# Thinning of semaphore waits and register loads in the expert pipeline

A Trainium2 kernel in raw Bass, reviewed for correctness before it was run.

## The reference

~~~python
import numpy as np
import jax
import jax.numpy as jnp
def _softmax(x, axis=-1):
    return jax.nn.softmax(x, axis=axis)
def _gelu(x):
    return jax.nn.gelu(x, approximate=True)
def _silu(x):
    return jax.nn.silu(x)
def _sigmoid(x):
    return jax.nn.sigmoid(x)
def _layernorm(x, axis=-1, eps=1e-05):
    m = jnp.mean(x, axis=axis, keepdims=True)
    v = jnp.var(x, axis=axis, keepdims=True)
    return (x - m) / jnp.sqrt(v + eps)
def _scatter_add(tgt, idx, src, axis=0):
    return tgt.at[idx].add(src)
def _segment_sum(src, seg, n):
    return jax.ops.segment_sum(src, seg, n)
kernel_name = 'mk_hybrid_d1_jaxref_r8_04bc92'
def setup_inputs(seed: int=0):
    np.random.seed(seed)
    _w = jnp.asarray
    def _L0_attn_a_setup():
        import jax, jax.numpy as jnp
        import numpy as np
        from jax import lax
        def _phi(x):
            return jax.nn.elu(x) + 1.0
        key = jax.random.key(seed)
        ks = jax.random.split(key, 5)
        B, T, D, H = (8, 512, 128, 64)
        x = jax.random.normal(ks[0], (B, T, D), dtype=jnp.float32)
        W_q = jax.random.normal(ks[1], (D, H), dtype=jnp.float32) * (1.0 / np.sqrt(D))
        W_k = jax.random.normal(ks[2], (D, H), dtype=jnp.float32) * (1.0 / np.sqrt(D))
        W_v = jax.random.normal(ks[3], (D, H), dtype=jnp.float32) * (1.0 / np.sqrt(D))
        W_o = jax.random.normal(ks[4], (H, D), dtype=jnp.float32) * (1.0 / np.sqrt(H))
        return {'x': x, 'W_q': W_q, 'W_k': W_k, 'W_v': W_v, 'W_o': W_o}
    _L0_attn_a_in = _L0_attn_a_setup()
    def _L0_attn_b_setup():
        import jax, jax.numpy as jnp
        import numpy as np
        from jax import lax
        B, S, H = (8, 512, 128)
        key = jax.random.key(seed)
        ks = jax.random.split(key, 9)
        x = jax.random.normal(ks[0], (B, S, H), dtype=jnp.float32)
        time_decay = jax.random.normal(ks[1], (H,), dtype=jnp.float32) * 0.01
        time_mix_k = jnp.ones((H,), dtype=jnp.float32) * 0.5
        time_mix_v = jnp.ones((H,), dtype=jnp.float32) * 0.5
        time_mix_r = jnp.ones((H,), dtype=jnp.float32) * 0.5
        sc = 1.0 / np.sqrt(H)
        Wk = jax.random.uniform(ks[2], (H, H), jnp.float32, -sc, sc)
        Wv = jax.random.uniform(ks[3], (H, H), jnp.float32, -sc, sc)
        Wr = jax.random.uniform(ks[4], (H, H), jnp.float32, -sc, sc)
        Wo = jax.random.uniform(ks[5], (H, H), jnp.float32, -sc, sc)
        return {'x': x, 'time_decay': time_decay, 'time_mix_k': time_mix_k, 'time_mix_v': time_mix_v, 'time_mix_r': time_mix_r, 'Wk': Wk, 'Wv': Wv, 'Wr': Wr, 'Wo': Wo}
    _L0_attn_b_in = _L0_attn_b_setup()
    def _L0_ffn_setup():
        import jax, jax.numpy as jnp
        import numpy as np
        D_MODEL = 128
        D_FF = 512
        N_EXPERTS = 8
        INIT_SCALE = 0.1
        def _trunc_normal(key, shape, std):
            return std * jax.random.truncated_normal(key, -2.0, 2.0, shape, dtype=jnp.float32)
        key = jax.random.key(seed)
        ks = jax.random.split(key, 5)
        x = jax.random.normal(ks[0], (4, 128, D_MODEL), dtype=jnp.float32)
        router_W = _trunc_normal(ks[1], (D_MODEL, N_EXPERTS), INIT_SCALE / np.sqrt(D_MODEL))
        router_b = jnp.zeros((N_EXPERTS,), dtype=jnp.float32)
        W1 = _trunc_normal(ks[2], (N_EXPERTS, D_MODEL, D_FF), INIT_SCALE / np.sqrt(D_MODEL))
        b1 = jnp.zeros((N_EXPERTS, D_FF), dtype=jnp.float32)
        W2 = _trunc_normal(ks[3], (N_EXPERTS, D_FF, D_MODEL), INIT_SCALE / np.sqrt(D_FF))
        b2 = jnp.zeros((N_EXPERTS, D_MODEL), dtype=jnp.float32)
        return {'x': x, 'router_W': router_W, 'router_b': router_b, 'W1': W1, 'b1': b1, 'W2': W2, 'b2': b2}
    _L0_ffn_in = _L0_ffn_setup()
    _d = {'L0_attn_a_x': _L0_attn_a_in['x'], 'L0_attn_a_W_q': _L0_attn_a_in['W_q'], 'L0_attn_a_W_k': _L0_attn_a_in['W_k'], 'L0_attn_a_W_v': _L0_attn_a_in['W_v'], 'L0_attn_a_W_o': _L0_attn_a_in['W_o'], 'L0_attn_b_time_decay': _L0_attn_b_in['time_decay'], 'L0_attn_b_time_mix_k': _L0_attn_b_in['time_mix_k'], 'L0_attn_b_time_mix_v': _L0_attn_b_in['time_mix_v'], 'L0_attn_b_time_mix_r': _L0_attn_b_in['time_mix_r'], 'L0_attn_b_Wk': _L0_attn_b_in['Wk'], 'L0_attn_b_Wv': _L0_attn_b_in['Wv'], 'L0_attn_b_Wr': _L0_attn_b_in['Wr'], 'L0_attn_b_Wo': _L0_attn_b_in['Wo'], 'L0_ffn_router_W': _L0_ffn_in['router_W'], 'L0_ffn_router_b': _L0_ffn_in['router_b'], 'L0_ffn_W1': _L0_ffn_in['W1'], 'L0_ffn_b1': _L0_ffn_in['b1'], 'L0_ffn_W2': _L0_ffn_in['W2'], 'L0_ffn_b2': _L0_ffn_in['b2']}
    _x0 = _d['L0_attn_a_x']
    _d['L0_attn_a_x'] = jax.random.normal(jax.random.fold_in(jax.random.key(seed), 1), (4, 1024, 128), dtype=_x0.dtype)
    del _x0
    return _d
def reference(L0_attn_a_x, L0_attn_a_W_q, L0_attn_a_W_k, L0_attn_a_W_v, L0_attn_a_W_o, L0_attn_b_time_decay, L0_attn_b_time_mix_k, L0_attn_b_time_mix_v, L0_attn_b_time_mix_r, L0_attn_b_Wk, L0_attn_b_Wv, L0_attn_b_Wr, L0_attn_b_Wo, L0_ffn_router_W, L0_ffn_router_b, L0_ffn_W1, L0_ffn_b1, L0_ffn_W2, L0_ffn_b2):
    def _L0_attn_a_ref(x, W_q, W_k, W_v, W_o):
        import jax, jax.numpy as jnp
        import numpy as np
        from jax import lax
        def _phi(x):
            return jax.nn.elu(x) + 1.0
        B, T, D = x.shape
        H = W_q.shape[1]
        q = _phi(jnp.einsum('btd,dh->bth', x, W_q))
        k = _phi(jnp.einsum('btd,dh->bth', x, W_k))
        v = jnp.einsum('btd,dh->bth', x, W_v)
        qT = jnp.swapaxes(q, 0, 1)
        kT = jnp.swapaxes(k, 0, 1)
        vT = jnp.swapaxes(v, 0, 1)
        S0 = jnp.zeros((B, H, H), dtype=x.dtype)
        z0 = jnp.zeros((B, H), dtype=x.dtype)
        def step(carry, inp):
            S, z = carry
            q_t, k_t, v_t = inp
            S = S + k_t[:, :, None] * v_t[:, None, :]
            z = z + k_t
            o_t = jnp.einsum('bij,bj->bi', S, q_t)
            denom = jnp.maximum(jnp.sum(z * q_t, axis=-1, keepdims=True), 1e-06)
            return ((S, z), o_t / denom)
        (_, _), oT = lax.scan(step, (S0, z0), (qT, kT, vT))
        o = jnp.swapaxes(oT, 0, 1)
        return jnp.einsum('bth,hd->btd', o, W_o)
    def _L0_attn_b_ref(x, time_decay, time_mix_k, time_mix_v, time_mix_r, Wk, Wv, Wr, Wo):
        import jax, jax.numpy as jnp
        import numpy as np
        from jax import lax
        B, S, H = (8, 512, 128)
        d = jnp.exp(-jnp.exp(time_decay))
        b, s, h = x.shape
        def step(state, xt):
            new_state = xt + state * d
            return (new_state, state)
        init = jnp.zeros((b, h), dtype=x.dtype)
        _, prev = lax.scan(step, init, jnp.swapaxes(x, 0, 1))
        prev = jnp.swapaxes(prev, 0, 1)
        k_in = x * time_mix_k + prev * (1.0 - time_mix_k)
        v_in = x * time_mix_v + prev * (1.0 - time_mix_v)
        r_in = x * time_mix_r + prev * (1.0 - time_mix_r)
        _k = jnp.einsum('bsh,oh->bso', k_in, Wk)
        v = jnp.einsum('bsh,oh->bso', v_in, Wv)
        r = jax.nn.sigmoid(jnp.einsum('bsh,oh->bso', r_in, Wr))
        out = r * jnp.einsum('bsh,oh->bso', v, Wo)
        return out
    def _L0_ffn_ref(x, router_W, router_b, W1, b1, W2, b2):
        import jax, jax.numpy as jnp
        import numpy as np
        D_MODEL = 128
        D_FF = 512
        N_EXPERTS = 8
        INIT_SCALE = 0.1
        def _trunc_normal(key, shape, std):
            return std * jax.random.truncated_normal(key, -2.0, 2.0, shape, dtype=jnp.float32)
        logits = jnp.einsum('bsd,de->bse', x.astype(jnp.float32), router_W) + router_b
        probs = jax.nn.softmax(logits, axis=-1)
        top1 = jnp.argmax(probs, axis=-1)
        mask = jax.nn.one_hot(top1, N_EXPERTS, dtype=x.dtype)
        gates = mask * probs.astype(x.dtype)
        h = jax.nn.relu(jnp.einsum('bsd,edf->besf', x, W1) + b1[:, None, :])
        y = jnp.einsum('besf,efd->besd', h, W2) + b2[:, None, :]
        out = jnp.einsum('bse,besd->bsd', gates, y)
        return out
    x = L0_attn_a_x
    x = x + _L0_attn_a_ref(_layernorm(x, axis=-1), L0_attn_a_W_q, L0_attn_a_W_k, L0_attn_a_W_v, L0_attn_a_W_o)
    x = x + _L0_ffn_ref(_layernorm(x, axis=-1), L0_ffn_router_W, L0_ffn_router_b, L0_ffn_W1, L0_ffn_b1, L0_ffn_W2, L0_ffn_b2)
    x = x + _L0_attn_b_ref(_layernorm(x, axis=-1), L0_attn_b_time_decay, L0_attn_b_time_mix_k, L0_attn_b_time_mix_v, L0_attn_b_time_mix_r, L0_attn_b_Wk, L0_attn_b_Wv, L0_attn_b_Wr, L0_attn_b_Wo)
    x = x + _L0_ffn_ref(_layernorm(x, axis=-1), L0_ffn_router_W, L0_ffn_router_b, L0_ffn_W1, L0_ffn_b1, L0_ffn_W2, L0_ffn_b2)
    return x
_drawn_inputs = setup_inputs
def setup_inputs(seed=0):
    import zlib
    import numpy as np
    out = dict(_drawn_inputs(seed))
    spreads = {'L0_attn_b_time_mix_k': (0.5, 0.2),
     'L0_attn_b_time_mix_v': (0.5, 0.6),
     'L0_attn_b_time_mix_r': (0.5, 0.6),
     'L0_ffn_router_b': (0.0, 0.279),
     'L0_ffn_b1': (0.0, 0.8),
     'L0_ffn_b2': (0.0, 0.276)}
    factors = {'L0_attn_a_W_q': 6.012,
     'L0_attn_a_W_k': 5.62,
     'L0_attn_a_W_v': 3.245,
     'L0_attn_a_W_o': 3.477,
     'L0_attn_b_time_decay': 64.0,
     'L0_ffn_W1': 8.0,
     'L0_ffn_W2': 8.0}
    for name, (base, spread) in spreads.items():
        noise = np.random.default_rng([zlib.crc32(name.encode()), seed]).standard_normal(out[name].shape)
        drawn = base * np.exp(spread * noise) if base else spread * noise
        out[name] = jnp.asarray(drawn.astype(out[name].dtype))
    for name, factor in factors.items():
        out[name] = (out[name] * factor).astype(out[name].dtype)
    return out
~~~

## The kernel before

This version passed the check below.

Parts that the change does not touch are left out, as marked.

~~~python
from contextlib import ExitStack
import concourse.bass as bass
from concourse import mybir
ALU = mybir.AluOpType
ACT = mybir.ActivationFunctionType
F32 = mybir.dt.float32
BF16 = mybir.dt.bfloat16
I32 = mybir.dt.int32
AX_X = mybir.AxisListType.X
P = 128
GT = 4
EPS = 1e-5
ROUND = 16582912.0
NB = 3
ND = 16
NW = 4
RW = 132
RSTD = P
MEAN = P + 1
GATE = P + 2
IDC = P + 3
NOWHERE = 65536
NORM_BATCHES = [[0], [1], [2, 3], [4, 5], [6, 7]]
MIX_NORM_BATCHES = [[0], [1], [2], [3], [4], [5], [6, 7]]
ROUTE_BATCHES = [[g] for g in range(8)]
STAGES = [(3, 9), (6, 12), (7, 18)]
CHOOSE_AT, COUNT_AT, PLACE_AT, TABLE_AT = 3, 5, 5, 7
TABLE_STEPS = (3, 1, 2)
ALL, WIDE = 9, 13
def after(eng, sem, n):
    if n > 0:
        eng.wait_ge(sem, n)
def batch_of(batches, g):
    return next(b for b, groups in enumerate(batches) if g in groups)
def batch_ending(batches, g):
    return next((b for b, groups in enumerate(batches) if groups[-1] == g), None)
def hybrid_block(nc, x, w_q, w_k, w_v, w_o, time_decay, mix_v, mix_r, rw_v, rw_r, rw_o,
                 router_w, router_b, w1b, w2, b2, out):
    B, T, D = x.shape
    H = w_q.shape[1]
    E, _, W1C = w1b.shape
    DF = w2.shape[1]
    assert D == P and 2 * H == P
    TOK = B * T
    NT = TOK // P
    NG = NT // GT
    assert T // P // GT == 2
    assert NORM_BATCHES[-1][-1] == ROUTE_BATCHES[-1][-1] == NG - 1
    C = DF // P
    ST = NT + E - 1
    GW = GT * P
    YC = P + 1 + E
    VC = H + E
    KC = VC + H
    LASTB = len(ROUTE_BATCHES) - 1
    LASTG = NG - 1
# ... lines 57 to 60 left out
    CAP = TOK + P
    CAPT = CAP // P
    SPARE = E - 1
    SR = E * CAP + SPARE * P
    x_tok = x.rearrange("b t d -> (b t) d")
    out_tok = out.rearrange("b t d -> (b t) d")
    sorted_rows = [nc.dram_tensor(f"sorted{l}", [SR, RW], F32).ap() for l in range(2)]
    sorted_tiles = [a.rearrange("(n p) w -> n p w", p=P) for a in sorted_rows]
    x_mid = nc.dram_tensor("x_mid", [TOK, D], F32).ap()
    x_src = [x_tok, x_mid]
    x_new = [x_mid, out_tok]
    with ExitStack() as ctx:
        def sb(name, shape, dt=F32):
            return ctx.enter_context(nc.sbuf_tensor(name, shape, dt))
        def sem(name):
            return ctx.enter_context(nc.semaphore(name))
        def psum(name, shape):
            return ctx.enter_context(nc.psum_tensor(name, shape, F32))
# ... lines 79 to 168 left out
        skip = sb("skip", [1, ST])
        ends = sb("ends", [1, E], I32)
        etab = sb("etab", [1, ST], I32)
        rtab = sb("rtab", [1, ST], I32)
        pad = sb("pad", [P, RW])
        pad16 = sb("pad16", [16, P // 16, RW])
        xs = [sb(f"xs{b}", [P, RW]) for b in range(ND)]
        xsn = [sb(f"xsn{b}", [P, D]) for b in range(NB)]
        xsT = [sb(f"xsT{b}", [P, P]) for b in range(NB)]
        w1all = sb("w1all", [P, E, W1C])
        w1s = [sb(f"w1s{b}", [P, W1C]) for b in range(NW)]
        hT = [sb(f"hT{b}", [P, C, P]) for b in range(NB)]
        ys = [sb(f"ys{b}", [P, D]) for b in range(ND)]
        s_const = sem("s_const")
        s_memset = sem("s_memset")
# ... lines 184 to 194 left out
        BOTH = "st1 rs1 xn xT xTe st2 ve2 rs2 lead oh pos posb place xnew lgs".split()
        AS = {n: sem(f"a_{n}") for n in BOTH + ("qkp vp rel v phi z zq kvT kv scores am upd state o oe y "
                                                "dmax rden lold lnew").split()}
        BS = {n: sem(f"b_{n}") for n in BOTH + "xnd scan mix sig vm x2T x2Te logits lnew".split()}
# ... lines 199 to 201 left out
        s_table = [sem(f"s_table{l}") for l in range(2)]
        s_etab = [sem(f"s_etab{l}") for l in range(2)]
        s_ends = [sem(f"s_ends{l}") for l in range(2)]
        s_gone = [sem(f"s_gone{l}") for l in range(2)]
# ... lines 206 to 208 left out
        s_sent = [[sem(f"s_sent{l}{s}") for s in range(len(STAGES))] for l in range(2)]
        s_xs = [sem(f"s_xs{b}") for b in range(ND)]
        s_w1all = sem("s_w1all")
        s_w1 = sem("s_w1")
        s_sct = [sem(f"s_sct{b}") for b in range(ND)]
        s_xsn = sem("s_xsn")
        s_xsT = sem("s_xsT")
        s_xsTe = sem("s_xsTe")
        s_hA = sem("s_hA")
        s_hD = sem("s_hD")
        s_rA = sem("s_rA")
        s_rD = sem("s_rD")
        s_pre = sem("s_pre")
        s_ye = sem("s_ye")
        s_ys = sem("s_ys")
        def stage_of_batch(b):
            return next(s for s, (last, _) in enumerate(STAGES) if b <= last)
        def stage_slots(s):
            first = sum(n for _, n in STAGES[:s])
            return range(first, first + STAGES[s][1])
        def stage_of_slot(i):
            return next(s for s in range(len(STAGES)) if i in stage_slots(s))
        def rows_of_stage(s):
            return GT * sum(len(groups) for b, groups in enumerate(ROUTE_BATCHES) if stage_of_batch(b) == s)
        def tiles(g):
            return slice(g * GT, (g + 1) * GT)
        def span(groups):
            return slice(groups[0] * GT, (groups[-1] + 1) * GT)
        def val(t):
            return rows[:, t, 0:D]
        def column(c, t):
            return rows[:, t, c:c + 1].rearrange("p t o -> p (t o)")
        def per_tile(a, n):
            return a.unsqueeze(2).to_broadcast([P, n, E])
        def dmas(l, i, nbuf):
            return 16 * (l * len(range(i % nbuf, ST, nbuf)) + i // nbuf + 1)
        def ring_total(l, b, nbuf):
            return 16 * l * len(range(b, ST, nbuf))
        def in_16(a):
            return a.rearrange("(p r) w -> p r w", p=16)
        def on_act(i):
            return C if i < ALL else C // 2 + 1 if i < WIDE else C // 2
        def shared(l, i):
            return l * (ST - ALL) + max(0, i + 1 - ALL)
        def multiplied(eng, l, i):
            if i < 0:
                l, i = l - 1, i + ST
            if l < 0:
                return
            if on_act(i) == C:
                eng.wait_ge(s_hA, l * ST + i + 1)
            else:
                eng.wait_ge(s_hD, shared(l, i))
        def activated(eng, l, i):
            if i < 0:
                l, i = l - 1, i + ST
            if l < 0:
                return
            eng.wait_ge(s_rA, l * ST + i + 1)
            if on_act(i) < C:
                eng.wait_ge(s_rD, shared(l, i))
        def x2_bank(g):
            return bank[1] if g == LASTG else bank[3]
        def fill_rows(eng, l, e):
            r = eng.value_load(ends[0:1, e:e + 1], min_val=0, max_val=E * CAP - P)
            eng.dma_start(in_16(sorted_rows[l][bass.ds(r, P), :]), pad16[:]).then_inc(s_fill[l], 16)
        block = ctx.enter_context(nc.Block())
        @block.sync
        def _(sp):
            def load_x(l, g):
                src = x_src[l].rearrange("(n p) d -> p n d", p=P)
                sp.dma_start(rows[:, tiles(g), 0:D], src[:, tiles(g), :]).then_inc(s_x_in[g], 16)
            def load_xs(l, i):
                after(sp, s_sct[i % ND], dmas(l, i, ND) - 16)
                r = sp.value_load(rtab[0:1, i:i + 1], min_val=0, max_val=SR // P - 1)
                sp.dma_start(xs[i % ND][:], sorted_tiles[l][bass.ds(r, 1)].rearrange("o p w -> (o p) w")
                             ).then_inc(s_xs[i % ND], 16)
            for l in range(2):
                load_x(l, 0)
                load_x(l, 1)
                if l == 0:
                    sp.dma_start(wo_lo[:], w_o).then_inc(s_wo, 16)
                    sp.wait_ge(s_zeroed, 1)
                    sp.dma_start(wox[H:P, 0:D], w_o).then_inc(s_wo, 16)
                    sp.dma_start(rtb[:], router_b.rearrange("(o e) -> o e", o=1).to_broadcast([P, E])
                                 ).then_inc(s_wo, 16)
                for g in range(2, NG):
                    load_x(l, g)
                if l == 0:
                    for dst, src in ((rwo, rw_o), (rwr, rw_r), (rwv, rw_v)):
                        sp.dma_start(dst[:], src).then_inc(s_wmix, 16)
                    for i, v in enumerate((time_decay, mix_v, mix_r)):
                        sp.dma_start(vec[:, i:i + 1], v.rearrange("(h o) -> h o", o=1)).then_inc(s_wmix, 16)
                    sp.dma_start(b2b[:].rearrange("p e d -> p (e d)"),
                                 b2.rearrange("e d -> (e d)").rearrange("(o n) -> o n", o=1).to_broadcast([P, E * D])
                                 ).then_inc(s_w2, 16)
                    for e in range(E):
                        sp.dma_start(w1all[:, e], w1b[e]).then_inc(s_w1all, 16)
                    for e in range(E):
                        sp.dma_start(w2s[:, e], w2[e].rearrange("(c f) d -> f c d", c=C)).then_inc(s_w2, 16)
                    sp.wait_ge(s_pad, 1)
                    for spare_of in range(2):
                        for n in range(SPARE):
                            sp.dma_start(in_16(sorted_rows[spare_of][E * CAP + n * P:E * CAP + (n + 1) * P, :]),
                                         pad16[:]).then_inc(s_spare, 16)
                for s in range(len(STAGES)):
                    if s == len(STAGES) - 1:
                        sp.wait_ge(s_ends[l], 1)
                        for e in range(E):
                            fill_rows(sp, l, e)
                        sp.wait_ge(s_spare, 2 * 16 * SPARE)
                        sp.wait_ge(s_fill[l], 16 * E)
                    sp.wait_ge(s_etab[l], 2 * (s + 1))
                    sp.wait_ge(s_sent[l][s], 16 * (rows_of_stage(s) + (l == 0 and s == 0)))
                    for i in stage_slots(s):
                        load_xs(l, i)
                for b in range(ND):
                    sp.wait_ge(s_sct[b], ring_total(l + 1, b, ND))
        @block.gpsimd
        def _(pool):
# ... lines 329 to 337 left out
            def late_constants():
# ... lines 339 to 350 left out
                nc.gpsimd.iota(rev8[:], pattern=[[-1, E]], base=E, channel_multiplier=0,
                               allow_small_or_imprecise_dtypes=True)
                nc.gpsimd.iota(cap8[:], pattern=[[CAP, E]], base=0, channel_multiplier=0,
                               allow_small_or_imprecise_dtypes=True)
                nc.gpsimd.iota(capt8[:], pattern=[[CAPT, E]], base=0, channel_multiplier=0,
                               allow_small_or_imprecise_dtypes=True)
                for s, (_, slots) in enumerate(STAGES):
                    first = stage_slots(s)[0]
                    nc.gpsimd.iota(slot_i[:, first:first + slots], pattern=[[1, slots]], base=0,
                                   channel_multiplier=0, allow_small_or_imprecise_dtypes=True)
                nc.gpsimd.iota(column(IDC, slice(0, NT)).bitcast(I32), pattern=[[P, NT]], base=0,
                               channel_multiplier=1).then_inc(s_const, 1)
            def scales(S, b):
                groups = (MIX_NORM_BATCHES if S is BS else NORM_BATCHES)[b]
                t = span(groups)
                n = GT * len(groups)
# ... lines 367 to 400 left out
            def send_tile(l, t):
                b = batch_of(ROUTE_BATCHES, t // GT)
                pool.indirect_dma_start(sorted_rows[l], bass.IndirectOffsetOnAxis(ap=place[:, t:t + 1], axis=0),
                                        rows[:, t, :], None).then_inc(s_sent[l][stage_of_batch(b)], 16)
            def send(l, S, g, half=None):
                if half != 1:
                    rows_ready(l, S, g)
                for t in range(g * GT + (GT // 2 if half == 1 else 0), (g + 1) * GT - (GT // 2 if half == 0 else 0)):
                    send_tile(l, t)
            def scatter(l, i):
                b = i % ND
                pool.wait_ge(s_ys, l * ST + i + 1)
                pool.indirect_dma_start(x_new[l], bass.IndirectOffsetOnAxis(ap=xs[b][:, IDC:IDC + 1].bitcast(I32),
                                                                            axis=0),
                                        ys[b][:], None, bounds_check=TOK - 1, oob_is_err=False
                                        ).then_inc(s_sct[b], 16)
            def experts(l):
                row_scales((AS, BS)[l], LASTB)
# ... lines 419 to 465 left out
        def _(act):
# ... lines 467 to 473 left out
            def norm(S, g):
                p = g % 2
                b = batch_of(MIX_NORM_BATCHES if S is BS else NORM_BATCHES, g)
                act.wait_ge(S["rs1"], 3 * b + (2 if S is AS else 3))
                after(act, S["xT"], g - 1)
                for j in range(GT // 2 if S is BS and g == 0 else GT):
                    t = g * GT + j
                    if S is AS:
                        last = nc.scalar.activation(xn[p][:, j], val(t), ACT.Copy, scale=rstd1[:, t:t + 1])
                    else:
                        last = nc.scalar.activation(xn[p][:, j], val(t), ACT.Identity, bias=nmr1[:, t:t + 1],
                                                    scale=rstd1[:, t:t + 1])
# ... lines 486 to 506 left out
                nc.scalar.copy(vT[g % 2][:], bank[2][0:VC, :]).then_inc(AS["v"], 1)
            def evac_kv(g):
                act.wait_ge(AS["kvT"], g + 1)
                after(act, AS["o"], g - 1)
                after(act, AS["lold"], g - 1)
                nc.scalar.copy(kv[g % 2][:, :, VC:KC], bank[1][:, 0:GT * H].rearrange("p (j c) -> p j c", j=GT))
                nc.scalar.copy(kv[g % 2][:, :, 0:VC], bank[3][:, 0:GT * VC].rearrange("p (j c) -> p j c", j=GT)
                               ).then_inc(AS["kv"], 1)
            def evac_o(g):
                act.wait_ge(AS["o"], g + 1)
                after(act, AS["y"], g - 1)
                nc.scalar.copy(op[g % 2][H:P, :], bank[5][H:P, :]).then_inc(AS["oe"], 1)
            def turned_weights():
                act.wait_ge(s_wc_pe, 2)
                nc.scalar.copy(woT[:], bank[3][:, 0:H]).then_inc(s_wc_act, 1)
            def router_weights():
                act.wait_ge(s_wc_pe, 3)
                nc.scalar.copy(wox[H:P, D + 1:YC], bank[3][H:P, H:H + E]).then_inc(s_wc_act, 1)
            def copy_w1(l, i):
                if l == 0 and i == 0:
                    act.wait_ge(s_w1all, 16 * E)
                activated(act, l, i - NW)
                act.wait_ge(s_etab[l], 2 * (stage_of_slot(i) + 1))
                e = act.value_load(etab[0:1, i:i + 1], min_val=0, max_val=E - 1)
                nc.scalar.copy(w1s[i % NW][:], w1all[:, bass.ds(e, 1), :].rearrange("p o f -> p (o f)")).then_inc(s_w1, 1)
            def attn_slot(k):
                if k < NG:
                    phi_parts(k)
                if k - 3 >= 0:
                    lexp(0, AS, k - 3)
                if 0 <= k - 1 < NG:
                    evac_kv(k - 1)
                if k == 0:
                    evac_xT(AS, 1, "vp")
                    turned_weights()
                    evac_v(0)
                    router_weights()
                    norm(AS, 2)
                    return
                if k == NG:
                    evac_o(k - 1)
                    row_veps(AS, k - 2)
                    copy_w1(0, 0)
                    return
                if k + 1 < NG:
# ... lines 552 to 576 left out
                if k + 1 < NG:
                    evac_xT(BS, k + 1, "mix")
                if k + 2 < NG:
                    norm(BS, k + 2)
                if k == 0:
                    gates_of_mix(0)
                if k == LASTG:
                    copy_w1(1, 0)
                    copy_w1(1, 1)
                    evac_x2T(k - 1)
                    lexp(1, BS, k - 2)
                    return
                if k - 1 >= 0:
                    row_veps(BS, k - 1)
                if k - 2 >= 0:
                    lexp(1, BS, k - 2)
                if k - 1 >= 0:
                    evac_x2T(k - 1)
            def experts(l):
                def evac_xs(i):
                    act.wait_ge(s_xsT, l * ST + i + 1)
                    multiplied(act, l, i - NB)
                    nc.scalar.copy(xsT[i % NB][:], bank[0][:, 0:P]).then_inc(s_xsTe, 1)
                def relu(i):
                    act.wait_ge(s_hA, l * ST + i + 1)
                    after(act, s_ye, l * ST + i - NB + 1)
                    for c in range(on_act(i)):
                        last = nc.scalar.activation(hT[i % NB][:, c], bank[2 + i % 2][:, c * P:(c + 1) * P], ACT.Relu,
                                                    bias=w1s[i % NW][:, DF + c:DF + c + 1])
                    last.then_inc(s_rA, 1)
                evac_xs(0)
                if l == 0:
                    copy_w1(0, 1)
                evac_xs(1)
                relu(0)
                if l == 1:
                    evac_x2T(LASTG)
                copy_w1(l, 2)
                for i in range(ST):
                    if i + 2 < ST:
                        evac_xs(i + 2)
                    if i + 1 < ST:
                        relu(i + 1)
                    if i == 0:
                        lexp(l, (AS, BS)[l], LASTB - 1)
                    if i == 1:
                        row_veps((AS, BS)[l], LASTB)
# ... lines 624 to 648 left out
        def _(dve):
            def moments(S, w, g):
# ... lines 651 to 656 left out
                for t in range(g * GT, (g + 1) * GT):
                    to = mv1[:, t] if w == 1 else rows[:, t, MEAN:MEAN + 2]
                    last = nc.vector.bn_aggr(to, stats[:, t])
                last.then_inc(done, 1)
            def first_moments(l, g):
                dve.wait_ge(s_x_in[g], 16 * (l + 1))
                moments((AS, BS)[l], 1, g)
            def choose(l, S, b, half=None):
                t = span(ROUTE_BATCHES[b])
                n = GT * len(ROUTE_BATCHES[b])
                steps = 5 if l == 0 else 4
                done = [steps * b + (3 if l == 0 else 2) * (half == 1)]
                def step(ins):
                    done[0] += 1
                    ins.then_inc(s_route[l], 1)
                    dve.wait_ge(s_route[l], done[0])
                rev = rev8[:].unsqueeze(1).to_broadcast([P, n, E])
                if half != 1:
                    logits_of(l, S, b, t, n, step)
                if half != 0:
                    argmax_of(S, b, t, n, rev, step)
            def logits_of(l, S, b, t, n, step):
# ... lines 679 to 683 left out
                elif b == LASTB:
                    dve.wait_ge(S["lnew"], 1)
                    sums = lnew[:, t]
                else:
                    dve.wait_ge(S["logits"], ROUTE_BATCHES[b][-1] + 1)
                    sums = bank[6][:, 0:n * E].rearrange("p (j e) -> p j e", e=E)
# ... lines 690 to 703 left out
            def placed(l, S, b):
# ... lines 705 to 721 left out
                if b == LASTB:
                    nc.vector.tensor_copy(ends[:], posb[b][0:1, n]).then_inc(s_ends[l], 1)
            outs = pair6[:, :, 0:2 * YC].rearrange("p b (j c) -> p b j c", c=YC)
            def by_bank(a):
# ... lines 726 to 857 left out
            def whole_tiles():
                half = (P - 1) / 2 / P
                for i in range(2):
                    nc.vector.tensor_scalar(whole8[:, i], capt8[:], -1.0, (-half, half)[i], ALU.mult, ALU.add)
            def slot_table(l, s, parts):
                n = [sum(TABLE_STEPS) * s + (0, 2, 5)[s] + sum(TABLE_STEPS[:parts[0]])]
                final = s == len(STAGES) - 1
                b, count = STAGES[s]
                where = stage_slots(s)
                i = slice(where[0], where[0] + count)
                def step(ins):
# ... lines 869 to 873 left out
                if 0 in parts:
# ... lines 875 to 878 left out
                    if s == 0:
                        step(nc.vector.tensor_tensor_scan(cumt[:, s], ones_col[0:1, 0:1].to_broadcast([1, E]),
                                                          ntile[:, s, 1], 0.0, ALU.mult, ALU.add))
                    else:
                        step(nc.vector.tensor_tensor_scan(cumt[:, s], ntile[:, s, 1], gone[:, s, 0:E], 0.0,
                                                          ALU.add, ALU.subtract))
                if 1 in parts:
                    nc.vector.tensor_tensor(past[:, i], slot_i[:, i].unsqueeze(2).to_broadcast([1, count, E]),
                                            per_slot(cumt[:, s]), ALU.is_ge)
                    if s == 0:
                        step(nc.vector.tensor_scalar(jump[:, s], ntile[:, s, 1], -1.0, float(CAPT), ALU.mult, ALU.add))
                    else:
                        step(nc.vector.tensor_tensor(jump[:, s], behind[:, s], ntile[:, s, 1], ALU.subtract))
                    with nc.allow_low_precision(reason="whole numbers below 2**24"):
                        nc.vector.tensor_reduce(etab[:, i], past[:, i, 0:E - 1], AX_X, ALU.add).then_inc(s_etab[l], 1)
                if 2 in parts:
                    step(nc.vector.tensor_tensor(prod[:, i], past[:, i], per_slot(jump[:, s]), ALU.mult))
                    step(nc.vector.tensor_reduce(skip[:, i], prod[:, i], AX_X, ALU.add))
                    nc.vector.scalar_tensor_tensor(out=rtab[:, i], in0=skip[:, i], scalar=gone[:, s, 0:1],
                                                   in1=slot_i[:, i], op0=ALU.add, op1=ALU.add).then_inc(s_etab[l], 1)
                if 3 in parts:
                    step(nc.vector.tensor_scalar(cover[:, s, 1:E + 1], cumt[:, s], float(count), None, ALU.min))
                    if s == 0:
                        step(nc.vector.tensor_tensor(gone[:, 1, 0:E], cover[:, s, 1:E + 1], cover[:, s, 0:E],
                                                     ALU.subtract))
                    else:
                        step(nc.vector.tensor_tensor(taken[:, s], cover[:, s, 1:E + 1], cover[:, s, 0:E], ALU.subtract))
                        step(nc.vector.tensor_tensor(gone[:, s + 1, 0:E], taken[:, s], gone[:, s, 0:E], ALU.add))
                    nc.vector.tensor_scalar(behind[:, s + 1], gone[:, s + 1, 1:E + 1], float(CAPT), None, ALU.add
                                            ).then_inc(s_gone[l], 1)
                    dve.wait_ge(s_gone[l], s + 1)
            def mix_weights(part):
                dve.wait_ge(s_setup_pe, part + 1)
                if part == 0:
                    nc.vector.tensor_copy(rwoT[:], bank[7][:, 0:P]).then_inc(s_setup_dve, 1)
                    nc.vector.tensor_scalar(mix_c[:], vec[:, 1:3], -1.0, 1.0, ALU.mult, ALU.add
                                            ).then_inc(s_setup_dve, 1)
                    return
                dve.wait_ge(s_setup_dve, 2)
                for w in range(2):
                    src = (bank[6][:, 0:P], bank[7][:, P:2 * P])[w]
                    share = (0.5, 1.0)[w]
                    nc.vector.tensor_scalar(wx[:, w], src, vec[:, 1 + w:2 + w], share, ALU.mult, ALU.mult)
                    last = nc.vector.tensor_scalar(wp[:, w], src, mix_c[:, w:w + 1], share, ALU.mult, ALU.mult)
                last.then_inc(s_setup_dve, 1)
            def experts(l):
                def norm_rows(i):
                    b = i % ND
                    dve.wait_ge(s_xs[b], dmas(l, i, ND))
                    after(dve, s_xsT, l * ST + i - NB + 1)
                    nc.vector.tensor_scalar(xsn[i % NB][:], xs[b][:, 0:D], xs[b][:, MEAN:MEAN + 1],
                                            xs[b][:, RSTD:RSTD + 1], ALU.subtract, ALU.mult).then_inc(s_xsn, 1)
                def hidden(i):
                    b = i % ND
                    e = dve.value_load(etab[0:1, i:i + 1], min_val=0, max_val=E - 1)
                    dve.wait_ge(s_xsn, l * ST + i + 1)
                    nc.vector.scalar_tensor_tensor(out=xs[b][:, 0:D],
                                                   in0=b2b[:, bass.ds(e, 1), :].rearrange("p o d -> p (o d)"),
                                                   scalar=xs[b][:, GATE:GATE + 1], in1=xs[b][:, 0:D],
                                                   op0=ALU.mult, op1=ALU.add).then_inc(s_pre, 1)
                    if on_act(i) == C:
                        return
                    dve.wait_ge(s_hD, shared(l, i))
                    after(dve, s_ye, l * ST + i - NB + 1)
                    for c in range(on_act(i), C):
                        f = (c - on_act(i)) * P
                        last = nc.vector.tensor_scalar(hT[i % NB][:, c], bank[4 + i % 2][:, f:f + P],
                                                       w1s[i % NW][:, DF + c:DF + c + 1], 0.0, ALU.add,
                                                       ALU.max)
                    last.then_inc(s_rD, 1)
                def add_y(i):
                    b = i % ND
                    dve.wait_ge(s_ye, l * ST + i + 1)
                    dve.wait_ge(s_pre, l * ST + i + 1)
                    after(dve, s_sct[b], dmas(l, i, ND) - 16)
                    nc.vector.scalar_tensor_tensor(out=ys[b][:], in0=bank[6 + i % 2][:, 0:P],
                                                   scalar=xs[b][:, GATE:GATE + 1], in1=xs[b][:, 0:D],
                                                   op0=ALU.mult, op1=ALU.add).then_inc(s_ys, 1)
                S = (AS, BS)[l]
                final = len(STAGES) - 1
                dve.wait_ge(s_w2, 16 * (1 + E))
                if l == 0:
                    denominators(LASTG)
                    add_attention(LASTG)
                    norm_rows(0)
                else:
                    norm_rows(0)
                    add_mix(LASTG)
                norm_rows(1)
                hidden(0)
                norm_rows(2)
                choose(l, S, LASTB - 1)
                for i in range(ST):
                    if i + 3 < ST:
                        norm_rows(i + 3)
                    if i + 1 < ST:
# ... lines 975 to 1022 left out
        def _(pe):
            def weights():
                pe.wait_ge(s_const, 1)
                pe.wait_ge(s_wattn, 16 * 4)
                nc.tensor.matmul(bank[1][:, 0:3 * H + E], center[:], wraw[:], start=True, stop=True
                                 ).then_inc(s_wc_pe, 1)
            def turn_output_weights():
                pe.wait_ge(s_wo, 16 * 3)
                nc.tensor.transpose(bank[3][:, 0:H], wo_lo[:], ident[0:H, 0:H]).then_inc(s_wc_pe, 1)
            def router_weights():
                pe.wait_ge(s_wc_act, 2)
                nc.tensor.matmul(bank[3][H:P, H:H + E], woT[:], wc[:, 3 * H:3 * H + E], start=True, stop=True
                                 ).then_inc(s_wc_pe, 1)
            def transpose_x(S, g):
# ... lines 1037 to 1172 left out
            def mix_rows(g):
# ... lines 1174 to 1176 left out
                for j in range(GT):
                    nc.tensor.matmul(mix_to(g, j), xnT[p][:, j * P:(j + 1) * P], wx[:].rearrange("p w d -> p (w d)"),
                                     start=(j % 2 == 0), stop=False, skip_group_check=True)
            def mix_scan(g, half):
                pe.wait_ge(BS["scan"], g + 1)
                for j in range(half * GT // 2, (half + 1) * GT // 2):
                    last = nc.tensor.matmul(mix_to(g, j), sc[g % 2][:, j * P:(j + 1) * P],
                                            wp[:].rearrange("p w d -> p (w d)"),
                                            start=False, stop=(j % 2 == 1), skip_group_check=True)
                if half == 1:
                    last.then_inc(BS["mix"], 1)
            def transpose_x2(g):
# ... lines 1189 to 1193 left out
            def logits(g):
                pe.wait_ge(BS["x2Te"], g + 1)
                to = bank[5] if g == LASTG else bank[6]
                if g < LASTG:
                    after(pe, BS["lgs"], g)
                for j in range(GT):
                    last = nc.tensor.matmul(to[:, E * j:E * (j + 1)],
                                            x2T[g % 2][:, j * P:(j + 1) * P], wc[:, 3 * H:3 * H + E],
                                            start=True, stop=True)
                last.then_inc(BS["logits"], 1)
            def mix_slot(k):
# ... lines 1205 to 1212 left out
                if k > 0:
                    mix_rows(k)
                mix_scan(k, 0)
                if 2 <= k < LASTG:
                    count(BS, k - 2, bank[7])
                if 0 <= k - 1:
                    transpose_x2(k - 1)
                mix_scan(k, 1)
                if k == LASTG:
                    count(BS, k - 2, bank[7])
            def setup_transposes():
                pe.wait_ge(s_wmix, 16 * 6)
                nc.tensor.transpose(bank[7][:, 0:P], rwo[:], ident[:])
                nc.tensor.transpose(bank[7][:, P:2 * P], rwr[:], ident[:]).then_inc(s_setup_pe, 1)
            def setup_product():
                pe.wait_ge(s_setup_dve, 1)
                nc.tensor.matmul(bank[6][:, 0:P], rwv[:], rwoT[:], start=True, stop=True).then_inc(s_setup_pe, 1)
            def experts(l):
                S = (AS, BS)[l]
                def turn(i):
                    pe.wait_ge(s_xsn, l * ST + i + 1)
                    after(pe, s_xsTe, l * ST + i)
                    nc.tensor.transpose(bank[0][:, 0:P], xsn[i % NB][:], ident[:]).then_inc(s_xsT, 1)
                def first(i):
                    pe.wait_ge(s_xsTe, l * ST + i + 1)
                    pe.wait_ge(s_w1, l * ST + i + 1)
                    for half, ready, used, n in ((0, s_hA, s_rA, l * ST + i - 1), (1, s_hD, s_rD, shared(l, i - 2))):
                        if half == 1 and on_act(i) == C:
                            continue
                        after(pe, used, n)
                        first_c, n = ((0, on_act(i)), (on_act(i), C - on_act(i)))[half]
                        for c in range(n):
                            f = (first_c + c) * P
                            mm = nc.tensor.matmul(bank[2 + 2 * half + i % 2][:, c * P:(c + 1) * P],
                                                  w1s[i % NW][:, f:f + P], xsT[i % NB][:], start=True, stop=True)
                        mm.then_inc(ready, 1)
                def second(i):
                    pe.wait_ge(s_etab[l], 2 * stage_of_slot(i) + 1)
                    e = pe.value_load(etab[0:1, i:i + 1], min_val=0, max_val=E - 1)
                    activated(pe, l, i)
                    after(pe, s_ys, l * ST + i - 1)
                    for c in range(C):
                        mm = nc.tensor.matmul(bank[6 + i % 2][:, 0:P], hT[i % NB][:, c],
                                              w2s[:, bass.ds(e, 1), c, :].rearrange("p o d -> p (o d)"),
                                              start=(c == 0), stop=(c == C - 1))
                    mm.then_inc(s_ye, 1)
                if l == 0:
                    project_out(LASTG)
                    keep_clock(3)
                turn(0)
                if l == 0:
                    pe.wait_ge(AS["v"], NG)
                    first(0)
                else:
                    pe.wait_ge(BS["vm"], LASTG)
                    first(0)
                turn(1)
                if l == 1:
                    transpose_x2(LASTG)
                for i in range(ST):
                    if i + 1 < ST:
                        if l == 1 and i + 1 == 3:
                            pe.wait_ge(BS["lnew"], 1)
                        first(i + 1)
# ... lines 1277 to 1280 left out
                    if i == 0:
                        if l == 0:
                            pe.wait_ge(AS["xnew"], NG)
                            pe.wait_ge(AS["lnew"], NG)
                        else:
                            pe.wait_ge(BS["lgs"], LASTB)
                    second(i)
# ... lines 1288 to 1312 left out
_INS = ['L0_attn_a_x', 'L0_attn_a_W_q', 'L0_attn_a_W_k', 'L0_attn_a_W_v', 'L0_attn_a_W_o',
# ... lines 1314 to 1316 left out
def kernel(**inputs):
# ... lines 1318 to 1326 left out
    for name in _INS:
        a = _np.ascontiguousarray(inputs[name])
        arrays[f"in_{name}"] = a
        args.append(nc.dram_tensor(f"in_{name}", a.shape, _mybir.dt.from_np(a.dtype), kind="ExternalInput").ap())
    out = nc.dram_tensor("out", inputs['L0_attn_a_x'].shape, _mybir.dt.float32, kind="ExternalOutput").ap()
# ... lines 1332 to 1335 left out
~~~

## The change

The expert loop spends sequencer time on waits that other waits already imply and on checked register loads. The change drops waits on `s_w1`, `s_ye`, `s_hA`, `s_hD`, `s_rA`, `s_rD`, `s_xsn`, `s_xsTe`, `s_ys`, `s_xsT`, `s_pre` and `s_sct` where a later instruction of an in-order engine already carries the ordering. Table entries are read through a leaner `entry` helper, and `s_etab` is awaited only at the slot that opens a stage. In `second`, the wait for the VectorE share of the hidden layer moves inside the chunk loop, so the chunks made by ScalarE can be multiplied earlier.

~~~diff
--- before.py
+++ after.py
@@ -249,29 +249,18 @@
         def on_act(i):
             return C if i < ALL else C // 2 + 1 if i < WIDE else C // 2
         def shared(l, i):
             return l * (ST - ALL) + max(0, i + 1 - ALL)
-        def multiplied(eng, l, i):
-            if i < 0:
-                l, i = l - 1, i + ST
-            if l < 0:
-                return
-            if on_act(i) == C:
-                eng.wait_ge(s_hA, l * ST + i + 1)
-            else:
-                eng.wait_ge(s_hD, shared(l, i))
-        def activated(eng, l, i):
-            if i < 0:
-                l, i = l - 1, i + ST
-            if l < 0:
-                return
-            eng.wait_ge(s_rA, l * ST + i + 1)
-            if on_act(i) < C:
-                eng.wait_ge(s_rD, shared(l, i))
+        def entry(eng, name, table, i, last):
+            r = eng.alloc_register(name)
+            eng.reg_load(r, table[0:1, i:i + 1])
+            return eng.snap(r, donate=True, min_val=0, max_val=last)
+        def opens_stage(i):
+            return i == stage_slots(stage_of_slot(i))[0]
         def x2_bank(g):
             return bank[1] if g == LASTG else bank[3]
         def fill_rows(eng, l, e):
-            r = eng.value_load(ends[0:1, e:e + 1], min_val=0, max_val=E * CAP - P)
+            r = entry(eng, f"end_{l}_{e}", ends, e, E * CAP - P)
             eng.dma_start(in_16(sorted_rows[l][bass.ds(r, P), :]), pad16[:]).then_inc(s_fill[l], 16)
         block = ctx.enter_context(nc.Block())
         @block.sync
         def _(sp):
@@ -279,9 +268,9 @@
                 src = x_src[l].rearrange("(n p) d -> p n d", p=P)
                 sp.dma_start(rows[:, tiles(g), 0:D], src[:, tiles(g), :]).then_inc(s_x_in[g], 16)
             def load_xs(l, i):
                 after(sp, s_sct[i % ND], dmas(l, i, ND) - 16)
-                r = sp.value_load(rtab[0:1, i:i + 1], min_val=0, max_val=SR // P - 1)
+                r = entry(sp, f"tile_{l}_{i}", rtab, i, SR // P - 1)
                 sp.dma_start(xs[i % ND][:], sorted_tiles[l][bass.ds(r, 1)].rearrange("o p w -> (o p) w")
                              ).then_inc(s_xs[i % ND], 16)
             for l in range(2):
                 load_x(l, 0)
@@ -524,11 +513,11 @@
                 nc.scalar.copy(wox[H:P, D + 1:YC], bank[3][H:P, H:H + E]).then_inc(s_wc_act, 1)
             def copy_w1(l, i):
                 if l == 0 and i == 0:
                     act.wait_ge(s_w1all, 16 * E)
-                activated(act, l, i - NW)
-                act.wait_ge(s_etab[l], 2 * (stage_of_slot(i) + 1))
-                e = act.value_load(etab[0:1, i:i + 1], min_val=0, max_val=E - 1)
+                if opens_stage(i):
+                    act.wait_ge(s_etab[l], 2 * stage_of_slot(i) + 1)
+                e = entry(act, f"w1_{l}_{i}", etab, i, E - 1)
                 nc.scalar.copy(w1s[i % NW][:], w1all[:, bass.ds(e, 1), :].rearrange("p o f -> p (o f)")).then_inc(s_w1, 1)
             def attn_slot(k):
                 if k < NG:
                     phi_parts(k)
@@ -594,13 +583,11 @@
                     evac_x2T(k - 1)
             def experts(l):
                 def evac_xs(i):
                     act.wait_ge(s_xsT, l * ST + i + 1)
-                    multiplied(act, l, i - NB)
                     nc.scalar.copy(xsT[i % NB][:], bank[0][:, 0:P]).then_inc(s_xsTe, 1)
                 def relu(i):
                     act.wait_ge(s_hA, l * ST + i + 1)
-                    after(act, s_ye, l * ST + i - NB + 1)
                     for c in range(on_act(i)):
                         last = nc.scalar.activation(hT[i % NB][:, c], bank[2 + i % 2][:, c * P:(c + 1) * P], ACT.Relu,
                                                     bias=w1s[i % NW][:, DF + c:DF + c + 1])
                     last.then_inc(s_rA, 1)
@@ -924,23 +911,26 @@
             def experts(l):
                 def norm_rows(i):
                     b = i % ND
                     dve.wait_ge(s_xs[b], dmas(l, i, ND))
-                    after(dve, s_xsT, l * ST + i - NB + 1)
+                    if i == NB:
+                        dve.wait_ge(s_xsT, l * ST + 1)
                     nc.vector.tensor_scalar(xsn[i % NB][:], xs[b][:, 0:D], xs[b][:, MEAN:MEAN + 1],
                                             xs[b][:, RSTD:RSTD + 1], ALU.subtract, ALU.mult).then_inc(s_xsn, 1)
                 def hidden(i):
                     b = i % ND
-                    e = dve.value_load(etab[0:1, i:i + 1], min_val=0, max_val=E - 1)
-                    dve.wait_ge(s_xsn, l * ST + i + 1)
+                    e = entry(dve, f"b2_{l}_{i}", etab, i, E - 1)
+                    if i == 0:
+                        dve.wait_ge(s_xsn, l * ST + 1)
+                    else:
+                        dve.wait_ge(s_pre, l * ST + i)
                     nc.vector.scalar_tensor_tensor(out=xs[b][:, 0:D],
                                                    in0=b2b[:, bass.ds(e, 1), :].rearrange("p o d -> p (o d)"),
                                                    scalar=xs[b][:, GATE:GATE + 1], in1=xs[b][:, 0:D],
                                                    op0=ALU.mult, op1=ALU.add).then_inc(s_pre, 1)
                     if on_act(i) == C:
                         return
                     dve.wait_ge(s_hD, shared(l, i))
-                    after(dve, s_ye, l * ST + i - NB + 1)
                     for c in range(on_act(i), C):
                         f = (c - on_act(i)) * P
                         last = nc.vector.tensor_scalar(hT[i % NB][:, c], bank[4 + i % 2][:, f:f + P],
                                                        w1s[i % NW][:, DF + c:DF + c + 1], 0.0, ALU.add,
@@ -948,10 +938,10 @@
                     last.then_inc(s_rD, 1)
                 def add_y(i):
                     b = i % ND
                     dve.wait_ge(s_ye, l * ST + i + 1)
-                    dve.wait_ge(s_pre, l * ST + i + 1)
-                    after(dve, s_sct[b], dmas(l, i, ND) - 16)
+                    if i == ST - 1:
+                        dve.wait_ge(s_pre, l * ST + i + 1)
                     nc.vector.scalar_tensor_tensor(out=ys[b][:], in0=bank[6 + i % 2][:, 0:P],
                                                    scalar=xs[b][:, GATE:GATE + 1], in1=xs[b][:, 0:D],
                                                    op0=ALU.mult, op1=ALU.add).then_inc(s_ys, 1)
                 S = (AS, BS)[l]
@@ -1230,29 +1220,30 @@
             def experts(l):
                 S = (AS, BS)[l]
                 def turn(i):
                     pe.wait_ge(s_xsn, l * ST + i + 1)
-                    after(pe, s_xsTe, l * ST + i)
                     nc.tensor.transpose(bank[0][:, 0:P], xsn[i % NB][:], ident[:]).then_inc(s_xsT, 1)
                 def first(i):
                     pe.wait_ge(s_xsTe, l * ST + i + 1)
-                    pe.wait_ge(s_w1, l * ST + i + 1)
-                    for half, ready, used, n in ((0, s_hA, s_rA, l * ST + i - 1), (1, s_hD, s_rD, shared(l, i - 2))):
+                    for half, ready in ((0, s_hA), (1, s_hD)):
                         if half == 1 and on_act(i) == C:
                             continue
-                        after(pe, used, n)
                         first_c, n = ((0, on_act(i)), (on_act(i), C - on_act(i)))[half]
                         for c in range(n):
                             f = (first_c + c) * P
                             mm = nc.tensor.matmul(bank[2 + 2 * half + i % 2][:, c * P:(c + 1) * P],
                                                   w1s[i % NW][:, f:f + P], xsT[i % NB][:], start=True, stop=True)
                         mm.then_inc(ready, 1)
                 def second(i):
-                    pe.wait_ge(s_etab[l], 2 * stage_of_slot(i) + 1)
-                    e = pe.value_load(etab[0:1, i:i + 1], min_val=0, max_val=E - 1)
-                    activated(pe, l, i)
-                    after(pe, s_ys, l * ST + i - 1)
+                    if opens_stage(i):
+                        pe.wait_ge(s_etab[l], 2 * stage_of_slot(i) + 1)
+                    e = entry(pe, f"w2_{l}_{i}", etab, i, E - 1)
+                    if on_act(i) == C:
+                        after(pe, s_ys, l * ST + i - 1)
+                    pe.wait_ge(s_rA, l * ST + i + 1)
                     for c in range(C):
+                        if c == on_act(i):
+                            pe.wait_ge(s_rD, shared(l, i))
                         mm = nc.tensor.matmul(bank[6 + i % 2][:, 0:P], hT[i % NB][:, c],
                                               w2s[:, bass.ds(e, 1), c, :].rearrange("p o d -> p (o d)"),
                                               start=(c == 0), stop=(c == C - 1))
                     mm.then_inc(s_ye, 1)
~~~

## The check

The check is the build for the chip, then a run in the instruction-level simulator with its race detector on. The run must end, and the outputs must be finite and agree with the reference within bounds. The ways it can end:

A. it passes
B. a data race: two accesses to the same memory (SBUF, PSUM or DRAM) that nothing orders, a PSUM bank conflict among them
C. a semaphore race: a wait that different increments can meet, or an increment or clear that is not ordered with a wait and can change what the wait sees
D. deadlock or hang: instructions wait on each other for ever, whether the build finds the cycle, the simulator stops, or the run times out
E. NaN or inf turns up in an output or on the way
F. wrong values: finite, but they differ from the reference by more than the check allows
G. a read of memory that was never written or still holds another tile's data, or an access out of bounds
H. the build refuses the kernel: no space, an operand or instruction that the hardware rules do not allow, or a check of the builder such as low-precision accumulation
I. the chip stops the program with an error

## The review, before the run

Numbers used: ST = 39, C = 4. `on_act` is 4 for slots 0–8, 3 for 9–12 and 2 from 13 on. Visible code and call patterns give these per-trip orders:
- PE trip i: `first(i+1)`, `turn(i+2)` (probably in the omitted lines), `second(i)`.
- ACT trip i: `evac_xs(i+2)`, `relu(i+1)`, then `copy_w1(i+3)`.
- DVE trip i: `norm_rows(i+3)`, `hidden(i+1)`, `add_y(i)`. The new `if i == ST - 1` wait on `s_pre` only makes sense with this order.

**Output banks 6 and 7 (least trust).** `second(i)` writes `bank[6 + i % 2]`, which `add_y(i-2)` reads on DVE. The old `after(pe, s_ys, l * ST + i - 1)` ordered the two. It now runs only under `if on_act(i) == C`, so slots 9–38 must be ordered some other way.
- `s_rD` does imply it, because `hidden(i)` follows `add_y(i-2)` on DVE. But that wait now sits at `if c == on_act(i)`. Chunk 0, with `start=True`, has already overwritten the bank after waiting only on `s_rA`.
- For i ≤ 36, `turn(i+2)` rescues it. It waits for `norm_rows(i+2)`, the head of DVE trip i-1, which follows `add_y(i-2)`.
- For i = 37 there is no `turn(39)`. The newest DVE event PE knows is `hidden(36)`, through the `s_rD` wait in `second(36)`. DVE trip 35 runs `hidden(36)` and then `add_y(35)`.
- `first(38)` waits on `s_xsTe`, whose chain ends at `norm_rows(38)`, the start of trip 35. `relu(37)` depends on `first(37)`, which is older still.
- So chunks 0 and 1 of `second(37)` write bank 7 with nothing ordering them after the read in `add_y(35)`.
- Slot 38 has the same gap: bank 6 against `add_y(36)`, with PE knowing only `hidden(37)`.

The Trainium skill's PSUM page says the hardware does not arbitrate a TensorE write against a VectorE read of one bank and quadrant. Likely timing has `add_y(35)` finished first, so values may well be right. A detector that follows semaphore order should still report the pair, first in layer 0.

**`w1s`, reuse by `copy_w1(i+3)`.** `relu(i+1)` waited for `first(i+1)`, which follows `second(i-1)`. That one waited on both `s_rA` and, where used, `s_rD` of slot i-1. All readers of the old slot are done. Safe.

**`w1s`, ready for `first(i)`.** `copy_w1(i)` precedes `evac_xs(i)` on ACT, and PE waits on `s_xsTe`. The same chain covers the bias reads. Safe.

**`xsT` and bank 0.** `turn(i)` follows `first(i-1)`, which waits on `s_xsTe` for slot i-1 and comes after `first(i-3)`. Safe.

**Banks 2–5.** `first(i)` follows `second(i-2)`, which waited on both `s_rA` and, where used, `s_rD` for that slot. Safe.

**`hT`.** `relu(i)` and DVE's share of `hidden(i)` wait for `first(i)`, after `second(i-2)`. The reader `second(i-3)` is done. Safe.

**`xsn`.** From i = 4, `add_y(i-4)` waited for `second(i-4)`, after `turn(i-3)`. Slot 3 has its own wait. Safe.

**`xs` in place.** The `s_pre` wait on `hidden(i-1)` covers `norm_rows(i)`. `hidden(i+1)` waits for `hidden(i)` before `add_y(i)`, and slot 38 waits explicitly. Safe.

**`ys`.** The dropped `s_sct` wait is implied: `load_xs(i)` waits on the same count before the DMA that `norm_rows(i)` awaits. Safe.

**`etab`.** Part 1 brings `s_etab` to 2s+1 and part 2 to 2s+2. Waits at slots 0, 9 and 21 suffice because slots run in order. DVE reads are covered by the `xs` load.

**Registers and bounds.** `entry` allocates a uniquely named register per use, loads and snaps it with the old limits. Register supply is the only build risk.

**Numerics and deadlock.** The arithmetic is unchanged. No wait has a higher threshold, and the new `s_pre` waits refer to earlier DVE work.

Chances: A 0.13, B 0.77, C 0.02, D 0.01, E 0.01, F 0.02, G 0.01, H 0.03, I 0.00.
Forecast: B

## The result

The version failed with a data race.

~~~text
PsumBankConflict: PSUM bank conflict (core 0): PE WRITE(pair6) and the earlier DVE READ(pair6) both use PSUM bank 7, partitions 0-31, and nothing orders them: the earlier instruction is DVE instruction #532 and engine PE is only synchronized with DVE instructions through #531. Two engines may not access one 2048-byte PSUM bank within the same 32-partition quadrant at the same time, reads included and whether or not their bytes overlap (here partitions 0-127 on DVE and 0-127 on PE): the bank is one single-ported RAM per partition and the hardware does not arbitrate. On trn2 the NEFF runs to completion and NRT reports TRAINIUM_NC_ERROR_TYPE_PSUM_COLLISION (NRT_EXEC_COMPLETED_WITH_ERR, code 1004), a colliding read can return corrupted data and a colliding Activation or DVE write is mostly dropped; measured for every pairing of a PE write, an Activation read or write and a DVE read or write in one block, clean across quadrants and across banks. Order the two with a semaphore wait, or put them on different banks. (neuron-cc's scheduler fences such pairs, in a pass concourse does not run; Tile serializes the accesses to each PSUM bank.)
Prior Instruction I-4198 : DVE TensorScalarPtr wait:S[s_ye]>=36 out=[dt.float32@ys3_set:[[128, 128], [1, 128]]] in=[dt.float32@pair6_set+512:[[1024, 128], [1, 128]], dt.float32@xs3_set+130:[[132, 128], [1, 1]], dt.float32@xs3_set:[[132, 128], [1, 128]]] op0=AluOpType.mult reverse0=False op1=AluOpType.add reverse1=False apply_transpose=False is_tensor_scalar_addr=False is_scalar_tensor_tensor=True is_tensor_tensor_scan=False negate_second_output=False  update:S[s_ys]++1
Current Instruction I-7309 :  PE Matmult out=[dt.float32@pair6_set+512:[[1024, 128], [1, 128]]] in=[dt.float32@w2s_set:R[PE_tmp_7307][[4096, 128], [1, 128]], dt.float32@hT1_set:[[512, 128], [1, 128]]] start_tensor_calc=True stop_tensor_calc=False tile_size=(128, 128) tile_position=(0, 0) 
~~~

## The repair

A later version passed the same check. Against the failing version:

~~~diff
--- before.py
+++ after.py
@@ -1230,21 +1230,20 @@
                         first_c, n = ((0, on_act(i)), (on_act(i), C - on_act(i)))[half]
                         for c in range(n):
                             f = (first_c + c) * P
                             mm = nc.tensor.matmul(bank[2 + 2 * half + i % 2][:, c * P:(c + 1) * P],
                                                   w1s[i % NW][:, f:f + P], xsT[i % NB][:], start=True, stop=True)
                         mm.then_inc(ready, 1)
                 def second(i):
                     if opens_stage(i):
                         pe.wait_ge(s_etab[l], 2 * stage_of_slot(i) + 1)
+                    after(pe, s_ys, l * ST + i - 1)
                     e = entry(pe, f"w2_{l}_{i}", etab, i, E - 1)
-                    if on_act(i) == C:
-                        after(pe, s_ys, l * ST + i - 1)
                     pe.wait_ge(s_rA, l * ST + i + 1)
                     for c in range(C):
                         if c == on_act(i):
                             pe.wait_ge(s_rD, shared(l, i))
                         mm = nc.tensor.matmul(bank[6 + i % 2][:, 0:P], hT[i % NB][:, c],
                                               w2s[:, bass.ds(e, 1), c, :].rearrange("p o d -> p (o d)"),
                                               start=(c == 0), stop=(c == C - 1))
                     mm.then_inc(s_ye, 1)
                 if l == 0:
~~~

## Why

**The instructions named.** The DVE instruction waits on `s_ye` >= 36 and reads `xs3` and `pair6_set+512`.
- `add_y(i)` waits for `l * ST + i + 1`. With ST = 39, the value 36 means layer 0, slot 35.
- This agrees with the rest of the message: 35 % 16 = 3 gives `xs3` and `ys3`, and `bank[6 + 35 % 2]` is bank 7.

The PE instruction is the `start=True`, `stop=False` matmul from chunk 0 of `hT1` into bank 7. The next slot on that bank is 37, and 37 % 3 = 1 gives `hT1`. It is therefore the first matmul of `second(37)`.

**The lines that cause it.** The version before the change ran `after(pe, s_ys, l * ST + i - 1)` on every slot. The change put it under `if on_act(i) == C:`, which holds only for slots 0–8. The same change moved the `s_rD` wait from the head of `second` into the chunk loop, at `if c == on_act(i)`.

Either wait at the head would order the bank. `hidden(37)` follows `add_y(35)` on DVE, so its `s_rD` increment implies that read. For slots from 13 on, however, `on_act(i)` is 2. Chunks 0 and 1 of `second(37)` are issued with no wait inside `second` but the one on `s_rA`, which ScalarE increments without having waited for `add_y(35)`.

**Why slot 37.** This uses the trip order inferred in the review, since some of those call lines are left out.
- For slots 9 to 36, `turn(i+2)` comes before `second(i)` and waits on `s_xsn` for `norm_rows(i+2)`. That opens DVE trip i-1, after `add_y(i-2)`.
- `second(37)` would need `turn(39)`, which does not exist with 39 slots.
- The newest DVE work PE has then waited for is `hidden(36)`, through `s_rD` >= 28 in `second(36)`.
- `add_y(35)` comes next on DVE.

The message says PE is synchronized through #531 and names #532. That fits `hidden(36)` followed directly by `add_y(35)`, although the message does not identify #531. It also supports the DVE order: had `add_y(35)` come before `hidden(36)`, the wait in `second(36)` would have covered it.

**The repair.** The line that cures the race is the now unconditional `after(pe, s_ys, l * ST + i - 1)`. For slot 37 of layer 0 it demands 36, and `add_y(35)` is the 36th increment of `s_ys`. Chunk 0 can no longer start before that read completes. This is a real order on the reading instruction itself, so the check is not merely silenced.

Moving the line ahead of `entry` has no part in the cure, because either position precedes chunk 0. The split `s_rD` wait stays in the repaired version. So do the removals of the other waits and the `entry` loads, and that version passes, so none of them fails this check once the `s_ys` wait is back.

Returning the `s_rD` wait to the head of `second` for slots from 9 on should also order the bank; not run.

**Not settled.** The same reasoning exposes slot 38 against `add_y(36)` on bank 6, and both slots in layer 1. Only the first conflict was reported. No run shows whether the two accesses would overlap in time.

## On a chip

Potentially yes: the Trainium skill's PSUM page says a TensorE write and a VectorE read of one bank and quadrant at the same time are not arbitrated, raise `PSUM_COLLISION` (status 1004) and can give the reader wrong data. Harm needs the write to overlap the read or to come before it. PE still has chunks 2 and 3 of `second(36)` and `first(38)` to run while `add_y(35)` may read, and no timing shown says whether the read always finishes in that gap.

## The review in hindsight

The review forecast B and named the pair that the tool reported: `second(37)` writing bank 7 against the read in `add_y(35)`, in layer 0.

The deciding step was to look for what else ordered the bank once the `s_ys` wait had been made conditional, and to follow that substitute to the end of the loop. It noted that `s_rD` implies the read but arrives after chunk 0. It then found that `turn(i+2)` covers slots up to 36, and wrote: "For i = 37 there is no `turn(39)`." Its account of what PE knows, up to `hidden(36)`, fits the tool's #531 and #532.

The trip order rested partly on lines that are left out. The review said so for `turn`, and drew the DVE order from the new `if i == ST - 1` wait. The message bears the DVE order out.

Its "Safe" verdicts on the other dropped waits are supported by the repaired version, which keeps all those removals and passes with the `s_ys` wait back.

## What to carry to other kernels

When a wait is dropped because another wait implies it, check that the other wait still comes before the first access, not merely before a later part of the same accumulation. A `start=True` matmul touches its bank at chunk 0. If the cover comes from a software-pipelined call for a later slot, trace the last trips, where that call no longer happens. A PSUM bank and quadrant used again needs an order against its reader on every slot, because there a TensorE write is not arbitrated against a VectorE read.
